# A change to a kernel

A Trainium2 kernel in raw Bass. Each change is traced through the code before it is run; then its result is given, and at the end why.

## The inputs

The reference program's inputs, by name, type and shape:

~~~text
x: float32 [32, 128, 512]
ctx_2048: float32 [32, 128, 512]
mask_1x1xSxS2_fc1: float32 [1, 1, 128, 128]
mask_Bx1xSxS2_ff1: float32 [32, 1, 128, 128]
L0_xattn_ln1_s: float32 [512]
L0_xattn_ln1_b: float32 [512]
L0_xattn_w_qkv: float32 [512, 1536]
L0_xattn_b_qkv: float32 [1536]
L0_xattn_w_ao: float32 [512, 512]
L0_xattn_b_ao: float32 [512]
L0_xattn_ln2_s: float32 [512]
L0_xattn_ln2_b: float32 [512]
L0_xattn_w_q: float32 [512, 512]
L0_xattn_b_q: float32 [512]
L0_xattn_w_kv: float32 [512, 1024]
L0_xattn_b_kv: float32 [1024]
L0_xattn_w_co: float32 [512, 512]
L0_xattn_b_co: float32 [512]
L0_xattn_ln3_s: float32 [512]
L0_xattn_ln3_b: float32 [512]
L0_xattn_w1: float32 [512, 2048]
L0_xattn_b1: float32 [2048]
L0_xattn_w2: float32 [2048, 512]
L0_xattn_b2: float32 [512]
~~~

## The kernel

This version passes the check below. Parts that the changes do not touch are left out, as marked.

~~~python
import math
from contextlib import ExitStack
import concourse.bass as bass
from concourse import mybir
from concourse.alu_op_type import AluOpType as ALU
ACT = mybir.ActivationFunctionType
F32 = mybir.dt.float32
F32R = mybir.dt.float32r
F16 = mybir.dt.float16
BF16 = mybir.dt.bfloat16
AX_X = mybir.AxisListType.X
P = 128
NH = 16
HD = 32
# ... lines 15 to 30 left out
def at(x):
    if isinstance(x, Looped):
        assert x.offset >= 0
        return x.register * x.rate + x.offset
    assert x > 0 or isinstance(x, int)
    return x
def xattn_layer(nc, a, out):
    B, S, H = a["x"].shape
    KC = H // P
    F = a["w1"].shape[1]
    FC = F // P
    GB = 2
    NG = B // GB
# ... lines 44 to 47 left out
    assert S == P and NH * HD == H and KC == 4 and NG >= 4 and NM >= 2
    with ExitStack() as top:
# ... lines 50 to 65 left out
        WK, WQ, WV, WO = range(4)
# ... lines 67 to 101 left out
        slot_splits = {
            (-1, 2): pieces(SELF, WK), (-1, 3): pieces(SELF, WQ), (-1, 6): pieces(SELF, WV),
            (0, 3): pieces(SELF, WO),
            (NG - 1, 0): pieces(CROSS, WK), (NG - 1, 1): pieces(CROSS, WQ, FRONT),
            (NG - 1, 2): pieces(CROSS, WQ, BACK),
            (NG - 1, 4): pieces(CROSS, WV, FRONT), (NG - 1, 5): pieces(CROSS, WV, BACK),
            (NG, 5): pieces(CROSS, WO),
            (2 * NG - 1, 5): pieces(UP, 0, FRONT), (2 * NG - 1, 6): pieces(UP, 0, BACK),
# ... lines 110 to 146 left out
                    engine.wait_ge(w_hi_done, piece_no((st, u, c)))
                    if st in (SELF, CROSS) and u == WO:
                        engine.wait_ge(row_done, st + 1)
                    engine.tensor_tensor(wt[LOW_AT[st]][:, u, c], raw(st, u, c), hi_t[:, u, c], ALU.subtract
                                         ).then_inc(w_lo_pool if pool else w_lo_done, 1)
        x_in = [sem(f"x_in{b}") for b in range(GB)]
        enc_in = [sem(f"enc_in{b}") for b in range(GB)]
        mask_in = [sem(f"mask_in{b}") for b in range(GB)]
# ... lines 155 to 161 stand in the diff
        def attention(st):
            def buf(name, shape, dt=F32):
                return sb(f"a_{name}", shape, dt, st)
            x_t = buf("x_t", [P, GB, H])
            xn = buf("xn", [P, GB, H])
            enc_t = buf("enc_t", [P, GB, H])
            res_t = buf("res_t", [P, GB, H])
            y_t = buf("y_t", [P, GB, H])
# ... lines 170 to 187 left out
            ps_t = ps("a_ps_t", [P, HQ, P], F32, st)
            ps_c = ps("a_ps_c", [P, KC, P], F32, st)
            ps_q = ps("a_ps_q", [P, KC, P], F32, st)
            ps_v = [x[:].rearrange("p c t -> p (c t)") for x in (ps_c, ps_q)]
            ps_r = ps_v[1]
            ps_o = ps("a_ps_o", [P, KC, P], F32, st)
            gN = 2 * NG
            def crosses(g):
# ... lines 196 to 203 stand in the diff
                if leads(g):
                    k = (g - gN) * GB + b
                    return mlp_xT[:, h, :, k * P:(k + 1) * P]
                return xT[:, h, :, b * P:(b + 1) * P]
            def weights(g, h):
                return wt[0 if h == HI else LOW_AT[crosses(g)]]
            def lag(g, n, by):
                return (g, n - by) if n >= by else (g - 1, n - by + NS)
            def slot_no(g, n):
                return g * NS + n + 1
            def run(engine, slot):
# ... lines 215 to 220 left out
                with engine.Fori(0, NG - 4) as i:
# ... lines 222 to 224 left out
                for g in (NG - 2, NG - 1, NG, NG + 1):
                    for n in range(NS):
                        slot(g, n, True, True, True)
                with engine.Fori(0, NG - 4) as i:
                    g = Looped(i, 1, NG + 2)
                    for n in range(NS):
                        slot(g, n, True, True, True)
                for n in range(NS):
                    slot(gN - 2, n, True, True, True)
                for n in range(NS):
                    slot(gN - 1, n, True, True, False)
                for n in range(NS):
                    slot(gN, n, False, True, False)
            def split_here(g, n):
                return slot_splits.get((g, n), []) if isinstance(g, int) else []
            def known(g, least):
                return not isinstance(g, int) or g >= least
            with nc.Block() as block:
                @block.sync
                def _(sp):
                    def row(g, b):
                        r = (g - gN if leads(g) else g - NG if crosses(g) else g) * GB + b
                        return r if isinstance(r, int) else bass.ds(at(r), 1)
                    def load_x(g, b):
                        if known(g, 1):
                            sp.wait_ge(s["xn_done"], at(g * GB - GB + b + 1))
                        src = x2_dram if leads(g) else x1_dram if crosses(g) else a["x"]
                        sp.dma_start(x_t[:, b], src[row(g, b)]).then_inc(x_in[b], 16)
                    def load_enc(g, b):
                        if known(g, NG + 1):
                            sp.wait_ge(s["encT_done"], at((g - NG) * GB - GB + b + 1))
                        sp.dma_start(enc_t[:, b], a["ctx"][row(g, b)]).then_inc(enc_in[b], 16)
                    def load_mask(g, b):
                        if known(g, 1):
                            sp.wait_ge(s["mask_ready"], at(2 * ((g - 1) * GB + b + 1)))
                        src = a["mask_cross"][row(g, b), 0] if crosses(g) else a["mask_self"][0, 0]
                        sp.dma_start(m_raw[:, b], src).then_inc(mask_in[b], 16)
                    def load_res(g, b):
                        if known(g, 1):
                            sp.wait_ge(s["y_done"], at((g - 1) * GB + b + 1))
                        src = x1_dram if crosses(g) else a["x"]
                        sp.dma_start(res_t[:, b], src[row(g, b)]).then_inc(res_in[b], 16)
                    def store(g, b):
                        sp.wait_ge(s["y_done"], at(g * GB + b + 1))
                        dst = x2_dram if crosses(g) else x1_dram
                        sp.dma_start(dst[row(g, b)], y_t[:, b]).then_inc(stored[b], 16)
                    def weight_piece(g, n):
                        if not isinstance(g, int):
# ... lines 273 to 277 left out
                        if g in (NG + 1, gN - 1):
                            if g == NG + 1 and n == 0:
                                sp.wait_ge(s["o_done"], NG * GB)
                                load_params(sp, UP)
                            load_raw(sp, UP, *divmod((g == gN - 1) * NS + n, KC))
                        if g == gN and n < 3:
                            done, count = (("k_done", KC), ("q_done", KC), ("v_done", GB))[n]
                            sp.wait_ge(s[done], gN * count)
# ... lines 286 to 292 stand in the diff
                            load_norm(sp, CROSS if g == NG - 2 else UP)
# ... lines 294 to 300 stand in the diff
                            load_enc(g + 1, 0)
                            load_enc(g + 1, 1)
                        if n == 3 and cur and nxt:
                            load_mask(g + 1, 0)
                            load_mask(g + 1, 1)
                        if n in (2, 5) and prev:
                            store(g - 1, n // 5)
                        if n in (4, 6) and cur:
# ... lines 309 to 325 left out
                def _(pe):
                    def scores(g, b):
                        pe.wait_ge(s["k_copied"], at((g + 1) * KC))
                        pe.wait_ge(s["q_copied"], at((g + 1) * KC))
                        if b > 0 or known(g, 1):
                            pe.wait_ge(s["masked"], at((g * GB + b) * KC))
                        cols = slice(b * P, (b + 1) * P)
                        for c in range(KC):
                            for j in range(HQ):
                                r = slice(HD * j, HD * (j + 1))
                                last = nc.tensor.matmul(ps_s[:, j, c], q_t[r, c, cols], k_t[r, c, cols],
                                                        start=True, stop=True)
                        last.then_inc(s["sc_done"], 1)
                    def transpose_probs(g, n):
                        pe.wait_ge(s["normal"], at(slot_no(g, n)))
                        if n >= 1 or known(g, 1):
                            pe.wait_ge(s["pT_copied"], at(slot_no(*lag(g, n, 1))))
                        for j in range(HQ):
                            last = nc.tensor.transpose(ps_t[:, j], p_s[:, n % 2, j], ident[:])
                        last.then_inc(s["pt_done"], 1)
                    def weigh_values(g, n):
                        b, c = divmod(n, KC)
                        pe.wait_ge(s["pT_copied"], at(slot_no(g, n)))
                        if c == 0:
                            pe.wait_ge(s["v_copied"], at(g * GB + b + 1))
                            if b > 0 or known(g, 1):
                                pe.wait_ge(s["cTl_done"], at(g * GB + b))
                        for j in range(HQ):
                            h = HQ * c + j
                            last = nc.tensor.matmul(ps_o[HD * j:HD * (j + 1), c], v_t[:, b, HD * h:HD * (h + 1)],
                                                    pT[:, n % 2, j], start=True, stop=True)
                        last.then_inc(s["pv_done"], 1)
                    def columns(g, unit, xt, c, done):
                        k = 0
                        for hw, hx in PASSES:
                            for kc in range(KC):
                                last = nc.tensor.matmul((ps_c if unit == WK else ps_q)[:, 0:GB],
# ... lines 363 to 365 left out
                        last.then_inc(s[done], 1)
                    def rows(g, unit, half, bank, lhs, done):
                        steps = [(hx, hw, kc) for hx, hw in PASSES for kc in range(KC)]
                        n = len(steps) // 2
                        for k in range(half * n, half * n + n):
                            hx, hw, kc = steps[k]
                            last = nc.tensor.matmul(bank, lhs(hx, kc), weights(g, hw)[:, unit, kc],
                                                    start=(k == 0), stop=(k == 2 * n - 1))
                        if half == 1:
                            last.then_inc(s[done], 1)
                    def keys(g, c):
                        if c == 0:
                            pe.wait_ge(s["xTl_done"], at((g + 1) * GB))
                            if crosses(g):
                                pe.wait_ge(s["encTl_done"], at((g - NG + 1) * GB))
                            if opens(g):
                                wait_split(pe, crosses(g), WK)
                        if c > 0:
                            pe.wait_ge(s["k_copied"], at(g * KC + c))
                        columns(g, WK, encT if crosses(g) else xT, c, "k_done")
                    def queries(g, c):
                        if c == 0 and opens(g):
                            wait_split(pe, crosses(g), WQ)
                        if c > 0:
                            pe.wait_ge(s["q_copied"], at(g * KC + c))
                        elif known(g, 2):
                            pe.wait_ge(s["y_copied"], at((g - 1) * GB))
                        elif known(g, 1):
                            pe.wait_ge(s["v_copied"], at(g * GB))
                        columns(g, WQ, xT, c, "q_done")
                    def values(g, b, half):
                        if half == 0:
                            if b == 0:
                                pe.wait_ge(s["k_copied"], at((g + 1) * KC))
                            elif known(g, 1):
                                pe.wait_ge(s["y_copied"], at((g - 1) * GB + 1))
                            else:
                                pe.wait_ge(s["q_copied"], at((g + 1) * KC))
                            if b == 0 and opens(g):
                                pe.wait_ge(row_ready, 1 + crosses(g))
                                wait_split(pe, crosses(g), WV)
                        kv_t = encT if crosses(g) else xT
                        rows(g, WV, half, ps_v[b], lambda h, kc: kv_t[:, h, kc, b * P:(b + 1) * P], "v_done")
                    def outputs(g, b, half, cur):
                        if half == 0:
                            pe.wait_ge(s["cTl_done"], at(g * GB + b + 1))
                            if b == 0:
                                if cur:
                                    pe.wait_ge(s["q_copied"], at((g + 2) * KC))
                                else:
                                    pe.wait_ge(s["y_copied"], at(g * GB))
                            elif cur:
                                pe.wait_ge(s["v_copied"], at((g + 2) * GB))
                            else:
                                pe.wait_ge(s["y_copied"], at(g * GB + 1))
                            if b == 0 and opens(g):
                                wait_split(pe, crosses(g), WO)
                        rows(g, WO, half, ps_r, lambda h, kc: cT[:, b, h, kc], "o_done")
                    def flip(src, b, done):
                        for kc in range(KC):
                            last = nc.tensor.transpose(ps_c[:, kc], src[:, b, kc * P:(kc + 1) * P], ident[:])
# ... lines 427 to 442 stand in the diff
                            outputs(g - 1, n // 3, 0, cur)
                        if n in (1, 2) and cur:
                            values(g, n - 1, 0)
                        if n >= 4 and nxt:
                            keys(g + 1, n - 4)
                        if cur if n >= 3 else prev:
                            weigh_values(*lag(g, n, 3))
                        if n == 0 and prev:
                            outputs(g - 1, 0, 1, cur)
                        if n in (1, 2) and cur:
                            values(g, n - 1, 1)
                        if n == 3 and prev:
                            outputs(g - 1, 1, 1, cur)
                        if n >= 4 and nxt:
                            queries(g + 1, n - 4)
                        if cur if n >= 2 else prev:
# ... lines 459 to 474 stand in the diff
                        pe.wait_ge(raw_in[st % 2][WO], arrived(st))
                        pe.wait_ge(cv_ready, st + 1)
                        for c in range(KC):
                            last = nc.tensor.matmul(ps_c[:].rearrange("p c t -> p (c t)"), cv[:, c],
                                                    raw(st, WO, c), start=(c == 0), stop=(c == KC - 1))
                        last.then_inc(row_done, 1)
                    pe.wait_ge(s_const, CONSTANTS)
                    run(pe, slot)
                @block.scalar
                def _(act):
                    def copy_probs(g, n):
                        act.wait_ge(s["pt_done"], at(slot_no(g, n)))
                        if n >= 2 or known(g, 1):
                            act.wait_ge(s["pv_done"], at(slot_no(*lag(g, n, 2))))
                        nc.scalar.copy(pT[:, n % 2], ps_t[:]).then_inc(s["pT_copied"], 1)
                    def exponent(g, n):
                        act.wait_ge(s["masked"], at(slot_no(g, n)))
                        if n >= 2 or known(g, 1):
                            act.wait_ge(s["pt_done"], at(slot_no(*lag(g, n, 2))))
                            act.wait_ge(s["inverted"], at(slot_no(*lag(g, n, 2))))
                        for j in range(HQ):
                            last = nc.scalar.activation(p_s[:, n % 2, j], t_s[:, n % 2, j], ACT.Exp, scale=-1.0,
                                                        bias=mx[:, n % 2, j:j + 1],
                                                        accum_out=sums[:, n % 2, j:j + 1])
                        last.then_inc(s["exp_done"], 1)
                    def copy_cols(g, c, unit, dst_t, done, copied):
                        act.wait_ge(s[done], at(g * KC + c + 1))
                        if known(g, 1):
                            act.wait_ge(s["sc_done"], at(g * GB))
                        if c == 0 and opens(g):
                            act.wait_ge(par_in[crosses(g)], par_loads(crosses(g)))
                        nc.scalar.activation(dst_t[:, c], (ps_c if unit == WK else ps_q)[:, 0:GB].rearrange("p b t -> p (b t)"), ACT.Identity,
                                             bias=bias_cols[:, crosses(g), KC * unit + c:KC * unit + c + 1]
                                             ).then_inc(s[copied], 1)
                    def copy_values(g, b):
                        act.wait_ge(s["v_done"], at(g * GB + b + 1))
                        if known(g, 1):
                            act.wait_ge(s["pv_done"], at(slot_no(g - 1, KC * b + KC - 1)))
                        nc.scalar.copy(v_t[:, b], ps_v[b]).then_inc(s["v_copied"], 1)
                    def output_row(g, b):
                        act.wait_ge(s["o_done"], at(g * GB + b + 1))
                        if known(g, 1):
# ... lines 517 to 523 left out
                    def flip_x(g, b):
                        free = [("q_done", g * KC)] if known(g, 1) else []
                        if leads(g):
                            free = [("sc_done", gN * GB)]
                        elif known(g, 1) and not crosses(g - 1):
                            free.append(("v_done", (g - 1) * GB + b + 1))
                        high_flip(x_cols(g, HI, b), "xT_done", g * GB + b + 1, free, "xTh_done")
                    def flip_enc(g, b):
                        free = [("k_done", g * KC), ("v_done", (g - 1) * GB + b + 1)] if known(g, NG + 1) else []
                        high_flip(encT[:, HI, :, b * P:(b + 1) * P], "encT_done", (g - NG) * GB + b + 1, free,
                                  "encTh_done")
                    def high_context(g, b):
                        act.wait_ge(s["pv_done"], at(slot_no(g, KC * b + KC - 1)))
                        if known(g, 1):
                            act.wait_ge(s["o_done"], at((g - 1) * GB + b + 1))
                        nc.scalar.copy(cT[:, b, HI], ps_o[:]).then_inc(s["cTh_done"], 1)
                    def slot(g, n, cur, prev, nxt):
                        if cur if n >= 3 else prev:
                            copy_probs(*lag(g, n, 3))
                        if cur if n >= 1 else prev:
                            exponent(*lag(g, n, 1))
                        if n >= 4 and nxt:
                            copy_cols(g + 1, n - 4, WK, k_t, "k_done", "k_copied")
                        if n == 2 and prev:
                            high_context(g - 1, 1)
                        if n == 6 and cur:
                            high_context(g, 0)
                        if cur or prev:
                            split_weights(g, n)
                        if n in (0, 3) and prev:
                            output_row(g - 1, n // 3)
                        if n in (1, 2) and cur:
                            copy_values(g, n - 1)
                        if n >= 4 and nxt:
# ... lines 558 to 571 stand in the diff
                                done, count = (("k_done", KC), ("q_done", KC), ("v_done", GB), ("o_done", GB))[u]
                                act.wait_ge(s[done], st * NG * count)
                            high_weights(act, [(st, u, c)], wt[0])
                    act.wait_ge(s_const, CONSTANTS)
                    run(act, slot)
                @block.vector
                def _(dve):
                    def scale_scores(g, n):
                        b, c = divmod(n, KC)
                        dve.wait_ge(s["sc_done"], at(g * GB + b + 1))
                        if c == 0:
                            dve.wait_ge(s["mask_ready"], at(2 * (g * GB + b + 1)))
                        nc.vector.tensor_tensor(ps_s[:, :, c], ps_s[:, :, c],
                                                m_mul[:, b].unsqueeze(1).to_broadcast([P, HQ, P]),
# ... lines 586 to 592 stand in the diff
                                out=t_s[:, n % 2, j], in0=ps_s[:, j, c], in1=m_add[:, b], scale=-1.0,
                                scalar=LEAST, op0=ALU.add, op1=ALU.min, accum_out=mx[:, n % 2, j:j + 1])
                        last.then_inc(s["masked"], 1)
                    def invert_sums(g, n):
                        dve.wait_ge(s["exp_done"], at(slot_no(g, n)))
                        if n >= 2 or known(g, 1):
                            dve.wait_ge(s["normal"], at(slot_no(*lag(g, n, 2))))
                        nc.vector.reciprocal(rcp[:, n % 2], sums[:, n % 2]).then_inc(s["inverted"], 1)
# ... lines 601 to 603 left out
                    def flip_x(g, b):
                        low_flip(x_cols(g, HI, b), x_cols(g, LO, b), "xTh_done", g * GB + b + 1, "xTl_done", ps_c)
                    def flip_enc(g, b):
                        cols = slice(b * P, (b + 1) * P)
                        low_flip(encT[:, HI, :, cols], encT[:, LO, :, cols], "encTh_done", (g - NG) * GB + b + 1,
                                 "encTl_done", ps_c)
                    def low_context(g, b):
                        low_flip(cT[:, b, HI], cT[:, b, LO], "cTh_done", g * GB + b + 1, "cTl_done", ps_o)
                    def statistics(g, b):
                        dve.wait_ge(x_in[b], at(16 * (g + 1)))
                        nc.vector.bn_stats(stat[:, b], x_t[:, b]).then_inc(s["stats_done"], 1)
                    def moments(g, b):
                        nc.vector.bn_aggr(mv[:, b], stat[:, b]).then_inc(s["aggr_done"], 1)
                    def centre(g, b):
                        k = g * GB + b + 1
                        dve.wait_ge(s["aggr_done"], at(k))
                        if known(g, 1):
                            dve.wait_ge(s["xT_done"], at(k - GB))
                        if isinstance(g, int) and g in (0, NG, gN) and b == 0:
                            dve.wait_ge(norm_in, 32 * (1 + g // NG))
                        nc.vector.scalar_tensor_tensor(
                            out=xn[:, b], in0=x_t[:, b], scalar=mv[:, b, 0:1], in1=norm_row[:, 0],
                            op0=ALU.subtract, op1=ALU.mult).then_inc(s["centred"], 1)
                    def norm(g, b):
                        k = g * GB + b + 1
                        dve.wait_ge(s["centred"], at(k))
                        dve.wait_ge(s["rstd_done"], at(k))
                        nc.vector.scalar_tensor_tensor(
# ... lines 632 to 664 stand in the diff
                            low_context(g, 0)
                        if cur or prev:
# ... lines 667 to 680 stand in the diff
                            dve.wait_ge(row_done, 1)
                        for c in range(KC):
                            k = KC * WV + c
                            last = nc.vector.tensor_scalar(cv[:, c], ones[:].to_broadcast([P, P]),
                                                           bias_cols[:, st, k:k + 1], None, ALU.mult)
                        last.then_inc(cv_ready, 1)
                    def add_row(st):
                        dve.wait_ge(row_done, st + 1)
                        nc.vector.tensor_tensor(bias_row[:, st], ps_v[0],
                                                bias_row[:, st], ALU.add).then_inc(row_ready, 1)
                    def split_weights(g, n):
                        if not isinstance(g, int):
                            return
                        if opens(g) and n == 0:
                            spread_value_bias(int(crosses(g)))
                        low_weights(nc.vector, split_here(g, n), wt[0], False)
                    for b in range(GB):
                        statistics(0, b)
                    for b in range(GB):
                        dve.wait_ge(s["stats_done"], b + 1)
                        moments(0, b)
                    for b in range(GB):
                        centre(0, b)
                    for b in range(GB):
                        norm(0, b)
# ... lines 706 to 708 left out
                def _(pool):
                    def root(g, b):
                        pool.wait_ge(s["aggr_done"], at(g * GB + b + 1))
                        nc.gpsimd.tensor_tensor(rstd[:, b], mv[:, b, 1:2], eps_t[:], ALU.add
                                                ).then_inc(s["eps_added"], 1)
                        pool.wait_ge(s["eps_added"], at(g * GB + b + 1))
                        nc.gpsimd.tensor_tensor(rstd[:, b], rstd[:, b], neg_half[:], ALU.pow
                                                ).then_inc(s["rstd_done"], 1)
                    def prepare_mask(g, b):
                        k = 2 * (g * GB + b)
                        pool.wait_ge(mask_in[b], at(16 * (g + 1)))
                        if known(g, 1):
                            pool.wait_ge(s["masked"], at(slot_no(g - 1, KC * b + KC - 1)))
# ... lines 722 to 725 left out
                    def normalise(g, n):
                        pool.wait_ge(s["inverted"], at(slot_no(g, n)))
                        nc.gpsimd.tensor_tensor(p_s[:, n % 2], p_s[:, n % 2],
                                                rcp[:, n % 2].unsqueeze(2).to_broadcast([P, HQ, P]),
                                                ALU.mult).then_inc(s["normal"], 1)
                    def output_row(g, b):
                        k = g * GB + b + 1
                        pool.wait_ge(s["y_copied"], at(k))
                        pool.wait_ge(s["res_ready"], at(k))
                        nc.gpsimd.tensor_tensor(y_t[:, b], y_t[:, b], res_t[:, b],
                                                ALU.add).then_inc(s["y_done"], 1)
                    def residual(g, b):
                        pool.wait_ge(res_in[b], at(16 * (g + 1)))
                        if b == 0 and opens(g):
                            pool.wait_ge(row_ready, 1 + crosses(g))
# ... lines 741 to 755 stand in the diff
                        if n == 6 and cur:
                            residual(g, 0)
                        if n == 0 and prev:
                            residual(g - 1, 1)
                    nc.gpsimd.memset(eps_t[:], EPS).then_inc(s_const, 1)
                    nc.gpsimd.memset(neg_half[:], -0.5).then_inc(s_const, 1)
                    nc.gpsimd.memset(ident[:], 0.0).then_inc(s_const, 1)
                    nc.gpsimd.memset(ones[:], 1.0).then_inc(s_const, 1)
# ... lines 764 to 767 left out
                    root(0, 0)
                    root(0, 1)
# ... lines 770 to 776 left out
        def mlp(st, x_src, dst):
# ... lines 778 to 794 left out
            def known(g, least):
                return not isinstance(g, int) or g >= least
# ... lines 797 to 802 left out
            def split_here(j):
                part = step_splits.get(j, [])
                return part, (down_hi if part and part[0][0] == DOWN else wt[0])
            def row(g, b):
                r = g * MB + b
                return r if isinstance(r, int) else bass.ds(at(r), 1)
            with nc.Block() as block:
                @block.sync
                def _(sp):
                    def load_x(g, b):
                        if b >= 2 or known(g, 2):
                            sp.wait_ge(m["m_xn_done"], at((g - 1) * MB + b - 1))
                        sp.dma_start(x_t[:, b % 2], x_src[row(g, b)]).then_inc(m_x_in[b], 16)
                    def load_res(g, b):
                        if known(g, 1):
# ... lines 818 to 822 left out
                    def steps(g, prev, nxt):
                        if prev:
# ... lines 825 to 831 left out
                        if nxt:
                            for b in range(MB):
                                load_x(g + 1, b)
                        if not prev:
                            for b in range(GB):
                                sp.wait_ge(stored[b], 16 * 2 * NG)
                    for b in range(GB):
                        sp.wait_ge(stored[b], 16 * (NG + 2 * MB // GB))
# ... lines 840 to 845 left out
                def _(pe):
                    def up(g, j):
                        if j == 0 and known(g, 1):
                            pe.wait_ge(m["m_xTl_done"], at(g * MB))
                        if j % KC == 0 and not known(g, 1):
                            wait_split(pe, UP, j // KC)
                        if j >= 2 or known(g, 1):
                            pe.wait_ge(m["gelu_done"], at(g * FC + j - 1))
                        k = 0
                        for hw, hx in PASSES:
                            for kc in range(KC):
                                last = nc.tensor.matmul(
# ... lines 858 to 860 left out
                        last.then_inc(m["h_done"], 1)
                    def down(g, j, b):
                        if b == 0:
                            pe.wait_ge(m["gl_done"], at(g * FC + j + 1))
                            if j % KC == 0 and not known(g, 1):
                                wait_split(pe, DOWN, j // KC)
                        if j == 0 and known(g, 1):
                            pe.wait_ge(m["m_y_done"], at((g - 1) * MB + b + 1))
                        for x, (hg, hw) in enumerate(PASSES):
                            last = nc.tensor.matmul(ps_y[b][:], g_r[:, j % 2, hg, b * P:(b + 1) * P],
                                                    w2[hw][:, j // KC, j % KC],
                                                    start=(j == 0 and x == 0), stop=(j == FC - 1 and x == 2))
                        if b == MB - 1 or j == FC - 1:
                            last.then_inc(m["down_done"], 1)
                    def flip(g, b):
                        pe.wait_ge(m["m_xn_done"], at((g - 1) * MB + b + 1))
                        if b >= 2 or known(g, 2):
                            pe.wait_ge(m["m_xTl_done"], at((g - 1) * MB + b - 1))
                        for kc in range(KC):
                            last = nc.tensor.transpose(ps_x[b % 2][:, kc], xn[:, b, kc * P:(kc + 1) * P], ident[:])
                        last.then_inc(m["m_xT_done"], 1)
                    def steps(g, prev, nxt):
                        for j in range(FC):
# ... lines 884 to 887 left out
                            if j >= FC - 2 and nxt:
                                flip(g + 1, j - FC + 2)
                        for b in range(MB):
                            down(g, FC - 2, b)
                            if b == 1 and nxt:
                                flip(g + 1, 2)
                        for b in range(MB):
                            if b == 1 and nxt:
# ... lines 896 to 899 left out
                def _(act):
                    def gelu(g, j):
                        act.wait_ge(m["h_done"], at(g * FC + j + 1))
                        if j >= 2 or known(g, 1):
# ... lines 904 to 910 left out
                    def high(g, j):
# ... lines 912 to 914 left out
                        elif known(g, 1):
                            act.wait_ge(m["down_done"], at(g * (FC + MB - 1) - (MB if j == 0 else 0)))
                        nc.scalar.copy(g_r[:, j % 2, HI], g_t[:, j % 2]).then_inc(m["gh_done"], 1)
                    def steps(g, prev, nxt):
                        for j in range(FC):
                            gelu(g, j)
                            high(g, j)
                            if not prev:
                                high_weights(act, *split_here(j))
                        if nxt:
# ... lines 925 to 928 left out
                def _(dve):
# ... lines 930 to 940 left out
                    def statistics(g, b):
                        dve.wait_ge(m_x_in[b], at(16 * g))
                        nc.vector.bn_stats(stat[:, b], x_t[:, b % 2]).then_inc(m["m_stats_done"], 1)
                    def norm(g, b):
                        k = (g - 1) * MB + b + 1
                        nc.vector.bn_aggr(mv[:, b], stat[:, b]).then_inc(m["m_aggr_done"], 1)
                        dve.wait_ge(m["m_aggr_done"], at(k))
                        if known(g, 2):
                            dve.wait_ge(m["m_xT_done"], at(k - MB))
                        nc.vector.scalar_tensor_tensor(
                            out=xn[:, b], in0=x_t[:, b % 2], scalar=mv[:, b, 0:1], in1=norm_row[:, 0],
                            op0=ALU.subtract, op1=ALU.mult).then_inc(m["m_centred"], 1)
                        dve.wait_ge(m["m_centred"], at(k))
                        dve.wait_ge(m["m_rstd_done"], at(k))
                        nc.vector.scalar_tensor_tensor(
                            out=xn[:, b], in0=xn[:, b], scalar=rstd[:, b], in1=norm_row[:, 1],
                            op0=ALU.mult, op1=ALU.add).then_inc(m["m_xn_done"], 1)
# ... lines 958 to 962 left out
                    def steps(g, prev, nxt):
                        for j in range(FC):
                            b = j - 4
                            norms = nxt and 0 <= b < MB
                            if norms:
                                statistics(g + 1, b)
                            low(g, j, g * MB + b + 1 if norms else None)
                            if norms:
                                norm(g + 1, b)
                            if not prev:
                                low_weights(nc.vector, *split_here(j), False)
                        if nxt:
# ... lines 975 to 980 left out
                def _(pool):
                    def root(g, b):
                        pool.wait_ge(m["m_aggr_done"], at((g - 1) * MB + b + 1))
                        nc.gpsimd.tensor_tensor(rstd[:, b], mv[:, b, 1:2], eps_t[:], ALU.add
                                                ).then_inc(m["m_eps_added"], 1)
                        pool.wait_ge(m["m_eps_added"], at((g - 1) * MB + b + 1))
                        nc.gpsimd.tensor_tensor(rstd[:, b], rstd[:, b], neg_half[:], ALU.pow
                                                ).then_inc(m["m_rstd_done"], 1)
# ... lines 989 to 992 left out
                    def steps(g, prev, nxt):
                        for j in range(FC):
                            if 8 <= j < 8 + MB:
                                residual(g, j - 8)
                            if nxt and 0 <= j - 4 < MB:
                                root(g + 1, j - 4)
                            if not prev:
# ... lines 1000 to 1026 left out
~~~

## The check

Each version is built for the chip and then run in the instruction-level simulator with its race detector on. The run must end, and the outputs must be finite and agree with the reference within bounds. A version can fail by a data race, a semaphore race, a deadlock, NaN or inf, wrong values, a read of memory that it has not written, or a refusal by the build. The simulator fills memory that was never written with NaN and refuses most reads of bytes that still belong to an earlier tile. The race detector takes semaphore waits and drains, with what follows from them, as order. Queue order serves between TensorE's matmuls and transposes, except in the row-tile case below; on another engine it does not order a compute instruction's write after an earlier compute instruction's read, whatever the distance. It also counts as data races, when nothing orders them, two engines on one PSUM bank and 32-partition quadrant, reads included; two matmuls from different row tiles of one tiling mode into one bank and quadrant; and two Pool instructions in which different Q7 cores both read or both write the same 16 partitions, the cores being counted from each operand's start partition. A wait on an engine's compute instruction covers its earlier compute instructions. Most reads of SBUF or PSUM bytes last written under another tensor's name are refused, padding included.

## Change 1, to the kernel above

~~~diff
--- before.py
+++ after.py
@@ -155,7 +155,7 @@
         res_in = [sem(f"res_in{b}") for b in range(GB)]
         stored = [sem(f"stored{b}") for b in range(GB)]
         names = ("sc_done pt_done pv_done k_done q_done v_done o_done xT_done encT_done cT_done exp_done pT_copied "
-                 "k_copied q_copied v_copied xTh_done encTh_done cTh_done scaled masked  inverted normal "
+                 "k_copied q_copied v_copied xTh_done encTh_done cTh_done scaled mask_begun masked  inverted normal "
                  "y_copied xTl_done encTl_done cTl_done stats_done aggr_done "
                  "rstd_done xn_done centred eps_added y_done mask_ready res_ready")
         s = {name: sem(name) for name in names.split()}
@@ -196,8 +196,17 @@
                 return (g.offset if isinstance(g, Looped) else g) >= NG
             def leads(g):
                 return isinstance(g, int) and g >= gN
-            def norms_next(g, cur, nxt):
-                return (cur and nxt) or leads(g + 1 if isinstance(g, int) else 0)
+            def norms_ahead(g):
+                return not isinstance(g, int) or g + 2 <= gN + 1
+            def flips(g, n, nxt):
+                if not nxt:
+                    at_end = {(gN - 1, 4): (gN, 0), (gN - 1, 5): (gN, 1), (gN, 0): (gN + 1, 0), (gN, 1): (gN + 1, 1)}
+                    return [("x", *at_end[g, n])] if (g, n) in at_end else []
+                if not crosses(g + 1):
+                    return [("x", g + 1, n - 2)] if n in (2, 3) else []
+                if opens(g + 1):
+                    return [("x", g + 1, n - 2), ("enc", g + 1, n - 2)] if n in (2, 3) else []
+                return [("x", g + 1, n)] if n < 2 else [("enc", g + 1, n - 2)] if n < 4 else []
             def opens(g):
                 return isinstance(g, int) and g in (0, NG)
             def x_cols(g, h, b):
@@ -286,7 +295,7 @@
                             for c in range(KC):
                                 load_raw(sp, DOWN, n, c)
                     def slot(g, n, cur, prev, nxt):
-                        if n == 3 and isinstance(g, int) and g in (NG - 2, gN - 2):
+                        if n == 0 and isinstance(g, int) and g in (NG - 2, gN - 2):
                             for b in range(GB):
                                 sp.wait_ge(stored[b], 16 * (NG - 4 if g == NG - 2 else NG + 3))
                             sp.wait_ge(s["xn_done"], (g + 2) * GB)
@@ -294,7 +303,7 @@
                         if n == 0 and isinstance(g, int) and g == NG + 1:
                             for b in range(GB):
                                 sp.wait_ge(stored[b], 16 * NG)
-                        if n == 3 and (nxt or leads(g + 2 if isinstance(g, int) else 0) and g < gN):
+                        if n == (0 if g != -1 else 2) and norms_ahead(g):
                             load_x(g + 2, 0)
                             load_x(g + 2, 1)
                         if n == 0 and cur and nxt and crosses(g + 1):
@@ -427,16 +436,27 @@
                         last.then_inc(s[done], 1)
                     def flip_x(g, b):
                         pe.wait_ge(s["xn_done"], at(g * GB + b + 1))
-                        if b == 1 and crosses(g) and not leads(g):
-                            pe.wait_ge(s["encTl_done"], at((g - NG) * GB + b))
-                        elif b == 1 or leads(g) and g > gN:
+                        if b == 1 and opens(g) and crosses(g):
+                            pe.wait_ge(s["encTl_done"], 1)
+                        elif b == 1:
                             pe.wait_ge(s["xTl_done"], at(g * GB + b))
+                        elif leads(g) and g > gN:
+                            pe.wait_ge(s["xTl_done"], g * GB)
+                        elif leads(g) or known(g, 1) and not crosses(g - 1):
+                            pe.wait_ge(s["v_copied"], at((g - 1) * GB + 1))
                         elif known(g, 1):
+                            pe.wait_ge(s["k_copied"], at(g * KC))
+                        if b == 1 and known(g, 1) and crosses(g - 1) and not leads(g):
                             pe.wait_ge(s["v_copied"], at((g - 1) * GB + 1))
                         flip(xn, b, "xT_done")
                     def flip_enc(g, b):
                         pe.wait_ge(enc_in[b], at(16 * (g - NG + 1)))
-                        pe.wait_ge(s["xTl_done"], at(g * GB + b + 1))
+                        if opens(g):
+                            pe.wait_ge(s["xTl_done"], g * GB + b + 1)
+                        elif b == 0:
+                            pe.wait_ge(s["xTl_done"], at(g * GB + GB))
+                        else:
+                            pe.wait_ge(s["encTl_done"], at((g - NG) * GB + b))
                         flip(enc_t, b, "encT_done")
                     def slot(g, n, cur, prev, nxt):
                         if n in (0, 3) and prev:
@@ -459,16 +479,12 @@
                             transpose_probs(*lag(g, n, 2))
                         if n == 0 and opens(g):
                             bias_products(g)
-                        if n in (2, 3) and nxt:
-                            flip_x(g + 1, n - 2)
-                            if crosses(g + 1):
-                                flip_enc(g + 1, n - 2)
+                        for what, k, b in flips(g, n, nxt):
+                            (flip_x if what == "x" else flip_enc)(k, b)
                         if n == 3 and cur:
                             scores(g, 1)
                         if n == 7 and nxt:
                             scores(g + 1, 0)
-                        if n in (0, 1, 4, 5) and leads(g):
-                            flip_x(g + n // 4, n % 4)
                     def bias_products(g):
                         st = int(crosses(g))
                         pe.wait_ge(s["k_copied"], (g + 1) * KC)
@@ -558,14 +574,10 @@
                             copy_cols(g + 1, n - 4, WQ, q_t, "q_done", "q_copied")
                         if not (cur or prev) and n < 4:
                             split_weights(g, n)
-                        if n in (2, 3) and nxt:
-                            flip_x(g + 1, n - 2)
-                            if crosses(g + 1):
-                                flip_enc(g + 1, n - 2)
+                        for what, k, b in flips(g, n, nxt):
+                            (flip_x if what == "x" else flip_enc)(k, b)
                         if not (cur or prev) and n >= 4:
                             split_weights(g, n)
-                        if n in (0, 1, 4, 5) and leads(g):
-                            flip_x(g + n // 4, n % 4)
                     def split_weights(g, n):
                         for st, u, c in split_here(g, n):
                             if st > SELF:
@@ -586,7 +598,7 @@
                                                 ALU.mult).then_inc(s["scaled"], 1)
                     def mask_scores(g, n):
                         b, c = divmod(n, KC)
-                        if not known(g, 1) and n < 2:
+                        if not known(g, 1) and (n < 2 or c == 0):
                             dve.wait_ge(s["scaled"], at(slot_no(g, n)))
                         for j in range(HQ):
                             last = nc.vector.tensor_tensor_reduce(
@@ -632,33 +644,38 @@
                             out=xn[:, b], in0=xn[:, b], scalar=rstd[:, b], in1=norm_row[:, 1],
                             op0=ALU.mult, op1=ALU.add).then_inc(s["xn_done"], 1)
                     def slot(g, n, cur, prev, nxt):
-                        ahead = norms_next(g, cur, nxt)
+                        ahead = norms_ahead(g)
                         if n == 1 and opens(g):
                             add_row(int(crosses(g)))
+                        if n % KC == 0 and (cur if n >= 2 else prev):
+                            invert_sums(*lag(g, n, 2))
                         if cur:
                             scale_scores(g, n)
-                        if n == 2 and ahead:
-                            norm(g + 1, 1)
-                        if n == 0 and ahead:
-                            statistics(g + 1, 0)
-                            statistics(g + 1, 1)
-                        if n == 0 and ahead and cur:
-                            dve.wait_ge(s["stats_done"], at((g + 1) * GB + 2))
-                        if cur if n >= 2 else prev:
+                        if n == 7 and ahead:
+                            norm(g + 2, 1)
+                        if n == 5 and ahead:
+                            statistics(g + 2, 0)
+                            statistics(g + 2, 1)
+                        if n == 5 and ahead and cur:
+                            dve.wait_ge(s["stats_done"], at((g + 2) * GB + 2))
+                        if n % KC == 0 and cur and known(g, 1):
+                            dve.wait_ge(s["scaled"], at(slot_no(g, n)))
+                            dve.sem_inc(s["mask_begun"], 1)
+                        if n % KC and (cur if n >= 2 else prev):
                             if cur:
                                 dve.wait_ge(s["scaled"], at(slot_no(g, n)))
                             invert_sums(*lag(g, n, 2))
                         if cur:
                             mask_scores(g, n)
-                        if n == 0 and ahead:
+                        if n == 5 and ahead:
                             if not cur:
-                                dve.wait_ge(s["stats_done"], (g + 1) * GB + 2)
-                            moments(g + 1, 0)
-                            moments(g + 1, 1)
-                        if n == 1 and ahead:
-                            centre(g + 1, 0)
-                            norm(g + 1, 0)
-                            centre(g + 1, 1)
+                                dve.wait_ge(s["stats_done"], (g + 2) * GB + 2)
+                            moments(g + 2, 0)
+                            moments(g + 2, 1)
+                        if n == 6 and ahead:
+                            centre(g + 2, 0)
+                            norm(g + 2, 0)
+                            centre(g + 2, 1)
                         if n == 2 and prev:
                             low_context(g - 1, 1)
                         if n == 6 and cur:
@@ -667,14 +684,10 @@
                             split_weights(g, n)
                         elif n < 4:
                             split_weights(g, n)
-                        if n in (2, 3) and nxt:
-                            flip_x(g + 1, n - 2)
-                            if crosses(g + 1):
-                                flip_enc(g + 1, n - 2)
+                        for what, k, b in flips(g, n, nxt):
+                            (flip_x if what == "x" else flip_enc)(k, b)
                         if not (cur or prev) and n >= 4:
                             split_weights(g, n)
-                        if n in (0, 1, 4, 5) and leads(g):
-                            flip_x(g + n // 4, n % 4)
                     def spread_value_bias(st):
                         dve.wait_ge(par_in[st], par_loads(st))
                         if st == CROSS:
@@ -741,15 +754,15 @@
                         nc.gpsimd.tensor_tensor(res_t[:, b], res_t[:, b], bias_row[:, crosses(g)],
                                                 ALU.add).then_inc(s["res_ready"], 1)
                     def slot(g, n, cur, prev, nxt):
+                        if cur if n >= 2 else prev:
+                            normalise(*lag(g, n, 2))
                         if n == 0 and cur:
                             prepare_mask(g, 1)
                         if n == 7 and nxt:
                             prepare_mask(g + 1, 0)
-                        if cur if n >= 2 else prev:
-                            normalise(*lag(g, n, 2))
-                        if n == 0 and norms_next(g, cur, nxt):
-                            root(g + 1, 0)
-                            root(g + 1, 1)
+                        if n == 5 and norms_ahead(g):
+                            root(g + 2, 0)
+                            root(g + 2, 1)
                         low_weights(nc.gpsimd, split_here(g, n), wt[0], True)
                         if n in (1, 4) and prev:
                             output_row(g - 1, n // 4)
~~~

### Trace

1. Hunks in order.
- Names: adds semaphore `mask_begun`.
- Helpers: `norms_next` becomes `norms_ahead` (group g+2), and `flips(g, n, nxt)` lists the transposes of each slot.
- SP: the norm-row reload moves from n == 3 to n == 0. `load_x(g + 2, ..)` moves to n == 0 (n == 2 for g == -1).
- PE: `flip_x` and `flip_enc` get new waits, writing bank tile `ps_c`; the slot loops over `flips`.
- Act: the same loop, reading `ps_c`.
- DVE: `mask_scores` waits on `scaled` at c == 0 too. `invert_sums` moves forward at n % KC == 0. Statistics, moments, centre and norm move to n = 5, 6, 7 for g+2, and `mask_begun` is incremented. These touch `stat`, `mv`, `xn`, `rcp`.
- DVE: flips from the list.
- Pool: `normalise` goes before `prepare_mask`; `root(g + 2)` runs at n == 5.

2. `mask_begun`: does any wait count on it? The only printed use is `dve.sem_inc(s["mask_begun"], 1)`, so it decides no order. The wait on `scaled` before it does.

3. Norms two groups ahead. At g = -1, `norms_ahead` gives 1 <= gN+1, so group 1 is normed in slot -1. `load_x(1, b)` waits for `xn_done` b+1, which the DVE prologue gives. `centre(1, b)` at n == 6 waits `xT_done` >= b+1; group 0 is flipped at n = 2, 3 of that slot. At a middle g, `centre(g+2, b)` waits `k - GB` = (g+1)*GB+b+1, the flip of g+1 earlier in slot g. At g = gN-1, `centre(gN+1)` needs the flips at n = 4, 5 of that slot, which precede n == 6. At g = gN there is no norm. `xn` is safely reused, with no cycle.

4. `stat`, `mv` and `rstd`: `statistics(g+2)` overwrites what `moments(g+1)` read. DVE has since passed `aggr_done` in `centre(g+1, 1)`, so that write is ordered. `moments(g+2)` overwrites `mv` after DVE waited `rstd_done` of g+1 in `norm`, which covers the Pool read. Pool's `root(g+2)` waits on an `aggr_done` increment that covers `norm(g+1)`.

5. SP at slot NG-2, n == 0: `stored[b] >= 16 * (NG - 4)`. Stores up to group NG-4 have been issued, so NG-3 per b; no hang. At slot gN-2 the wait is 16*(NG+3) against 2NG-3 stores issued. The old n == 3 position had the same number issued for b = 1, because `store(g - 1, 1)` comes at n == 5. So NG >= 6 follows and the move adds no hang. `xn_done` >= (g+2)*GB is met at n == 7 of the slot before.

6. DVE masks: at c == 0 and g >= 1 the slot waits on `scaled` before the increment; at g = 0 `mask_scores` waits itself. `invert_sums(*lag(0, 2))` = (g-1, 6) at n == 0 needs `exp_done`, which Act gives at n == 7 of slot g-1. Closed.

7. Self flips and `ps_c`. Slot g < NG-1: flips of g+1 at n = 2, 3. The last user of `ps_c` is `values(g, 0, ..)` at n == 1, through `ps_v[0]`. `flip_x(g+1, 0)` waits `v_copied` >= g*GB+1, its copy. b == 1 waits `xTl_done` (g+1)*GB+1. Then `keys(g+1, 0)` waits `xTl_done` (g+2)*GB. Ordered.

8. Slot NG-1: x0, enc0, x1, enc1. Waits are `v_copied`, `xTl_done` NG*GB+1, `encTl_done` 1, `xTl_done` NG*GB+2. Each flip awaits the low copy of the previous one.

9. Cross slots: the list becomes x0 at n = 0, x1 at n = 1, enc0 at n = 2, enc1 at n = 3. Now the flip of x0 comes before `values(g, 0)`, which sits at n == 1 and writes the same `ps_c`. Does `values` wait for that flip's readers? Its lines are `if b == 0: pe.wait_ge(s["k_copied"], at((g + 1) * KC))`; `row_ready` is awaited only when `opens(g)`. No hunk alters it.

10. By hand, g = NG+1. PE n = 0, last: `flip_x(NG+2, 0)` waits `xn_done` and `k_copied` >= (NG+2)*KC, then four transposes into `ps_c`, incrementing `xT_done`. PE n = 1, first: `outputs` is for n in (0, 3) only, so `values(NG+1, 0, 0)` comes next. Its wait is `k_copied` >= (NG+2)*KC, already met. Its matmuls then write `ps_v[0]`, the bytes of `ps_c`. Act's `high_flip` starts only after `xT_done`, and DVE's `low_flip(.., ps_c)` only after `xTh_done`. Neither read is awaited by PE: `xTl_done` (NG+2)*GB+1 is waited on only by `flip_x(NG+2, 1)`, after both halves of `values`.

11. Could another wait cover it? Between the two PE pieces stands nothing but `scores`, guarded by n == 3 or 7. So the matmul write of `ps_c` and the reads by Act and DVE are unordered. Besides the overwritten bytes, the Trainium skill's PSUM page states that TensorE writing and ScalarE or VectorE reading one bank and quadrant together is a collision, with no arbitration by the chip.

12. Slot NG itself. `bias_products(NG)` leaves the bias row in `ps_c` at n == 0, then `flip_x(NG+1, 0)` overwrites it, waiting only on `xn_done` and `k_copied`. `add_row` runs on DVE at n == 1, after the DVE part of that flip at n == 0. So it reads transposed x instead of the row product; that read is ordered after the flip, hence a wrong `bias_row` rather than an unordered one. `values(NG, 0)` waits `row_ready` 2, which covers the earlier `low_flip`, so step 10's race first stands at slot NG+1.

13. Final flips: `flip_x(gN, 0)` at (gN-1, 4) waits `v_copied` (gN-1)*GB+1; no keys follow, since nxt is False. `flip_x(gN+1, 0)` waits `xTl_done` (gN+1)*GB. Act's `sc_done` gN*GB covers PE's earlier reads; what `mlp_xT` overlays is left out.

14. Weighing: two faults, both from the cross flips at n = 0. The bias row would give wrong values only when outputs are compared. The `ps_c` write by `values` against the flip's readers is unordered on every schedule from slot NG+1 on, and the race detector meets it during the run. The forecast is a data race on `ps_c`.

Verdict before the run: it fails with a data race (chance of passing: 3 in 100).

### Result

The version failed with a data race.

~~~text
PsumBankConflict: PSUM bank conflict (core 0): Activation READ(a_ps_c) and the earlier PE WRITE(a_ps_c) both use PSUM bank 5, partitions 0-31, and nothing orders them: the earlier instruction is PE instruction #4343 and engine Activation is only synchronized with PE instructions through #4340.
Prior Instruction I-2478 :  PE Matmult out=[dt.float32@a_ps_c_set:[[512, 128], [1, 512]]] in=[dt.float32r@wt0_set+5120:[[8192, 128], [1, 512]], dt.float32r@a_encT_set+1536:[[2048, 128], [1, 128]]] start_tensor_calc=False stop_tensor_calc=False tile_size=(128, 128) tile_position=(0, 0) 
Current Instruction I-4633 : ACT TensorCopy wait:S[q_done]>=72 out=[dt.float32r@a_xT_set:[[2048, 128], [256, 4], [1, 128]]] in=[dt.float32@a_ps_c_set:[[512, 128], [1, 512]]]  update:S[xTh_done]++1
~~~

## Trying a fix

Step 10's fault: `q_done>=72` is group 18's `flip_x` on Activation; PE #4343 is a group 17 `values` matmul, three past the covered #4340. `values` must await `xTl_done`, which covers both readers. Step 12's overwritten row needs `add_row` before that flip, and `row_ready` awaited by PE.

~~~diff
--- before.py
+++ after.py
@@ -407,4 +407,6 @@
                             if b == 0:
                                 pe.wait_ge(s["k_copied"], at((g + 1) * KC))
+                                if crosses(g) and not leads(g + 1):
+                                    pe.wait_ge(s["xTl_done"], at((g + 1) * GB + 1))
                             elif known(g, 1):
                                 pe.wait_ge(s["y_copied"], at((g - 1) * GB + 1))
@@ -447,4 +449,6 @@
                         elif known(g, 1):
                             pe.wait_ge(s["k_copied"], at(g * KC))
+                            if opens(g - 1):
+                                pe.wait_ge(row_ready, 2)
                         if b == 1 and known(g, 1) and crosses(g - 1) and not leads(g):
                             pe.wait_ge(s["v_copied"], at((g - 1) * GB + 1))
@@ -646,6 +650,4 @@
                     def slot(g, n, cur, prev, nxt):
                         ahead = norms_ahead(g)
-                        if n == 1 and opens(g):
-                            add_row(int(crosses(g)))
                         if n % KC == 0 and (cur if n >= 2 else prev):
                             invert_sums(*lag(g, n, 2))
@@ -685,4 +687,6 @@
                         elif n < 4:
                             split_weights(g, n)
+                        if n == 0 and opens(g):
+                            add_row(int(crosses(g)))
                         for what, k, b in flips(g, n, nxt):
                             (flip_x if what == "x" else flip_enc)(k, b)
~~~

The low copy follows the high copy, so `xTl_done` orders both reads before `values`. Group gN-1 is excepted because its next flip comes at n == 4. `add_row` now follows `spread_value_bias` and comes before DVE's part of that flip in the same slot, so PE's wait on `row_ready` closes no cycle. Slot 0 keeps its order. The remaining risk is a later fault at the final flips, whose `mlp_xT` overlay is left out; a pass is likely. Chance of passing: 83 in 100.

The patched version passed the check.

The patched version passed in the simulator; it was not run on a chip. The pass bears out the pair of patches together; neither was run alone, and no failing run had shown the overwritten bias row. The two added waits and the moved `add_row` cure both faults and keep the early flips. That `low_flip` reads `ps_c` after `xTh_done` and before it raises `xTl_done` is taken from its name and arguments, since its body is left out. In the cross slots before `gN - 1`, `values(g, 0)` now waits for both copies of the first flip, and in slot `NG` that flip waits for `add_row`. The forecast's open point, the `mlp_xT` overlay, raised no complaint.

## Why change 1 failed

The check's rule decides the case: two engines on one PSUM bank and quadrant need an order, reads included. `values` awaited a `k_copied` count that the flip had already met, so it said nothing about the flip's readers. Before the change the flip came after `values(g, 0)`, and the tile's next write, by `flip_enc(g + 1, 0)`, awaited the flip's `xTl_done`. On a chip, the PSUM page of the Trainium skill says, colliding readers mostly get wrong data.

The trace in hindsight. The forecast before the first run was right; steps 9 to 11 decided it. Step 10's slot NG+1 fits group 17, as `NG` is 16.

Step 14's "from slot NG+1 on" is too wide: the race ends with slot gN-2, since slot gN-1 flips at n = 4 and 5, after `values`, and slot gN flips at n = 0 and 1 but runs no `values`.

Step 12's second fault stands in the failing code, but the run stopped before outputs were compared. The patched version removes it by reading the row before the flip. Step 2 speaks only of printed uses of `mask_begun`, and step 13 leaves the overlay of `mlp_xT` open; the pass raises no complaint there, which settles nothing about the chip.

To carry over. When transposes into a shared PSUM tile move ahead of another writer of that tile on TensorE, check that the later writer is ordered after the transposes' readers, by its own wait or by what follows from others, since its old wait may already be met before them. Check too that whatever still has to be read from the tile is read before the transposes.
